# A change to a kernel

A Trainium2 kernel in raw Bass. Each change is traced through the code before it is run; then its result is given, and at the end why.

## The inputs

The reference program's inputs, by name, type and shape:

~~~text
x: float32 [4096, 128]
adj: float32 [4096, 4096]
L0_gnn_context: float32 [4096, 256]
L0_gnn_W_common: float32 [128, 256]
L0_gnn_w_left: float32 [128]
L0_gnn_b_left: float32 []
L0_gnn_w_right: float32 [128]
L0_gnn_b_right: float32 []
L0_ffn_Wr: float32 [128, 8]
L0_ffn_br: float32 [8]
L0_ffn_ln_g: float32 [8, 128]
L0_ffn_ln_b: float32 [8, 128]
L0_ffn_W1: float32 [8, 128, 512]
L0_ffn_b1: float32 [8, 512]
L0_ffn_W2: float32 [8, 512, 128]
L0_ffn_b2: float32 [8, 128]
~~~

## The kernel

This version passes the check below. Parts that the changes do not touch are left out, as marked.

~~~python
import concourse.bass as bass
from concourse import mybir
from contextlib import ExitStack
FP32 = mybir.dt.float32
FP32R = mybir.dt.float32r
U32 = mybir.dt.uint32
ALU = mybir.AluOpType
BF16 = mybir.dt.bfloat16
I32 = mybir.dt.int32
U8 = mybir.dt.uint8
ACT = mybir.ActivationFunctionType
AX_X = mybir.AxisListType.X
P = 128
N = 4096
D = 128
T = N // P
KC = 256 // P
IT = 4
G = T // IT
GI = IT * P
JC = 512
C = N // JC
# ... lines 23 to 25 left out
E = 8
H = 512
HB = H // P
DA = D + 1
SLOPE = 0.2
EPS = 1e-5
CT = 4
PAIRS = 4
XT = 8
# ... lines 35 to 39 left out
PW = D + 2
TR = 2 * P
REGION = N + TR
NT = 2 * N // TR + E - 1
EARLY = 16
OPENED = 32
LATE = 2 * E
UNROLL = 8
LAST = (NT - 1) // UNROLL
XS = 4
PADS = E * REGION
SPARE = NT - 2 * N // TR
class Count:
    def __init__(self, engine, sem):
        self.engine, self.sem, self.base, self.n = engine, sem, 0, 0
# ... lines 55 to 58 left out
    def mark(self, instruction):
        instruction.then_inc(self.sem, 1)
        self.n += 1
    def wait(self, but=0):
        self.engine.wait_ge(self.sem, self.base + self.n - but)
# ... lines 64 to 69 left out
def build(nc, x, adj, context, W_common, w_left, b_left, w_right, b_right,
          Wr, br, ln_g, ln_b, W1, b1, W2, b2, out):
    ctx = ExitStack()
    with ctx:
        def sb(name, shape, dt=FP32):
            return ctx.enter_context(nc.sbuf_tensor(name, shape, dt))
        def sem(name):
            return ctx.enter_context(nc.semaphore(name))
# ... lines 78 to 80 left out
        xt = sb("x_rows", [P, T, D])
# ... lines 82 to 88 left out
        ln_rows = sb("ln_and_b1_rows", [2 * E + E * HB, P])
        ln_cols = sb("ln_and_b1_columns", [P, 2 * E + E * HB])
        gcol, bcol, b1c = ln_cols[:, 0:E], ln_cols[:, E:2 * E], ln_cols[:, 2 * E:2 * E + E * HB]
        b2_row = sb("b2_row", [P, E * D])
# ... lines 93 to 98 stand in the diff
        wc_sb = sb("w_common", [P, KC * P])
        wlr = sb("w_left_right", [P, 2])
# ... lines 101 to 117 left out
        pm = sb("post_mean_scratch", [P, 2, 8, IT])
        y1 = sb("y1", [P, IT, D])
# ... lines 120 to 132 left out
        rden = sb("rden", [P, IT])
# ... lines 134 to 137 left out
        pay = sb("payload", [P, IT, 2, PW])
        padt = sb("padding", [P, 2 * E, PW])
        rows_of = sb("rows_per_expert", [P, E])
        full = sb("full_tiles", [P, 3, E])
        bounds = sb("tile_bounds", [P, 3 * E])
        starts = sb("tile_starts", [P, 3 * E])
        counts = sb("late_counts", [P, 2, LATE])
        past = sb("tiles_past", [P, LATE])
        upto = sb("up_to", [P, LATE, LATE])
# ... lines 147 to 160 left out
        w1e = sb("w1_of_tile", [P, 2, 2, H], FP32R)
        hT = sb("hidden_T", [P, 2, HB, TR])
        xs = sb("tile_rows", [P, XS, 2, PW])
        yb = sb("y_biased", [P, 2, 2, D])
        xT_hi = sb("tile_T_high", [P, 2, TR], FP32R)
        xT_lo = sb("tile_T_low", [P, 2, TR], FP32R)
        sb("rest_of_ring", [P, RING * IT * JC - 2 * 2 * H - 2 * HB * TR - XS * 2 * PW - 2 * 2 * TR - 2 * 2 * D])
        QT = T // 4
# ... lines 169 to 173 left out
        ps = ctx.enter_context(nc.psum_tensor("psum", [P, 8, 512], FP32))
        SUMS, TURN, Y_T, BETA = 0, 2, 6, 7
        MAXES = TURN + 1
        psH, psX, psY = 0, 4, (5, 7)
        ld_small, ld_x, ld_w1, ld_w2 = sem("ld_small"), [sem(f"ld_x{k}") for k in range(T // XT)], sem("ld_w1"), sem("ld_w2")
        ld_ctx = [sem(f"ld_ctx{k}") for k in range(T // CT)]
        ld_bias, ld_biases, ld_ln_rows = sem("ld_bias"), sem("ld_left_right_bias"), sem("ld_ln_rows")
        ln_cols_ps, ln_cols_ok, lefts = sem("ln_cols_ps"), sem("ln_cols_ok"), sem("lefts_done")
        adj_ld = [sem(f"adj_loaded{k}") for k in range(RING)]
        consts, rows_sb = sem("consts_ready"), sem("folded_rows_sb")
        dve_own, act_own, pool_own, pool_held = sem("dve_own"), sem("act_own"), sem("pool_own"), sem("pool_held")
        folded, folded_sb = sem("folded"), sem("folded_sb")
        ctxT_ps, ctxT_sb, ctxT_used = sem("ctxT_ps"), sem("ctxT_sb"), sem("ctxT_used")
        rowmax, maxes_ps, allmax, v_ready, beta_in, beta_ok = (
            sem(n) for n in ("rowmax", "row_maxima_everywhere", "allmax", "v_ready", "beta_in", "beta_row_ok"))
        brow_ps = sem("brow_ps")
        var_ready, rstd_ready = sem("var_ready"), sem("rstd_ready")
        tested_first, tested, turned, masked, p_free = (
            sem(n) for n in ("first_adj_tested", "adj_tested", "adj_turned", "masked", "p_free"))
        sums_free, first_sums = sem("sums_free"), sem("first_sums_done")
        y_ready, yT_ps, yT_sb, lg_ps, lg_in, lg_exp = (sem(n) for n in ("y_ready", "yT_ps", "yT_sb", "lg_ps", "lg_in", "lg_exp"))
        rden_ok, relu_ok, x_new, stats_ok, norm_ok = (sem(n) for n in ("rden_ok", "relu_ok", "x_new", "stats_ok", "norm_ok"))
        xn_ready, pay_ready, either_ok, rank_ps, slot_ok, scattered = (sem(n) for n in ("xn_ready", "pay_ready", "either_ok", "rank_ps", "slot_ok", "scattered"))
        lnb_ps, bias_ready, table_ok, pads_out = sem("lnb_ps"), sem("bias_ready"), sem("table_ok"), sem("pads_out")
# ... lines 198 to 204 stand in the diff
        h_ps, h_gelu, spares_set, spares_out = sem("h_ps"), sem("h_gelu"), sem("spares_set"), sem("spares_out")
        y_ps, y_added, y_gated, row_info = sem("y_ps"), sem("y_added"), sem("y_gated"), sem("row_info")
        sent = [sem(f"result_sent{k}") for k in range(UNROLL)]
        PIECES = ((0, 0, QT), (1, 0, QT), (2, 0, QT), (3, 0, QT // 2), (3, QT // 2, QT))
        res_ld, summed, stored = [sem(f"results_loaded{k}") for k in range(len(PIECES))], sem("summed"), sem("stored")
# ... lines 210 to 213 left out
        def wait_tested(engine, n):
            if n < EARLY_TESTS:
                engine.wait_ge(tested_first, n + 1)
            else:
                engine.wait_ge(tested, n - EARLY_TESTS + 1)
        def by_group(rows):
            return rows.rearrange("p (g i) d -> p g (i d)", i=IT)
        def steps(engine, body, before):
            for k in range(EARLY):
                for serve in before.get(k, ()):
                    serve()
                body(k // UNROLL, k % UNROLL)
            for serve in before.get(EARLY, ()):
                serve()
            with engine.Fori(EARLY // UNROLL, LAST) as h:
                for q in range(UNROLL):
                    body(h, q)
            for q in range(NT - UNROLL * LAST):
                for serve in before.get(UNROLL * LAST + q, ()):
                    serve()
                body(LAST, q)
# ... lines 235 to 240 left out
        def _(sp):
            def load(n):
                sp.dma_start(ring[:, n % RING], adj_v[n // C, n % C]).then_inc(adj_ld[n % RING], 16)
            def context_in(k):
                at = slice(CT * k, CT * (k + 1))
                sp.dma_start(by_group(ctx_sb[:, at]), context_v[:, k * CT // IT:(k + 1) * CT // IT]).then_inc(ld_ctx[k], 16)
            def x_in(k):
                at = slice(XT * k, XT * (k + 1))
# ... lines 249 to 259 left out
            for n in range(RING, G * C):
# ... lines 261 to 267 left out
                if n == 3 * C:
                    sp.wait_ge(ctxT_ps, PAIRS)
                    sp.wait_ge(lefts, 1)
                    sp.dma_start(w1.rearrange("p (e h) -> p e h", e=E), W1.rearrange("e d h -> d e h")).then_inc(ld_w1, 16)
                if n == 5 * C:
                    sp.wait_ge(lefts, 3)
                    sp.dma_start(w2.rearrange("p (e k d) -> p e k d", e=E, k=HB), W2.rearrange("e (k p) d -> p e k d", p=P)).then_inc(ld_w2, 16)
                wait_tested(sp, n - RING)
                load(n)
            def pads(e0, e1):
                sp.wait_ge(pads_known, 1)
                for e in range(e0, e1):
                    at = sp.value_load(pad_at[0:1, e:e + 1], min_val=e * REGION, max_val=e * REGION + N)
                    sp.dma_start(routed_rows[bass.ds(at, TR)].rearrange("(a p) w -> p a w", p=P), padt[:, 2 * e:2 * e + 2]).then_inc(pads_out, 16)
            def all_rows_out():
                sp.wait_ge(pads_out, 16 * E)
                sp.wait_ge(table_ok, 2)
                sp.wait_ge(scattered, 16 * 2 * T)
            wait_tested(sp, G * C - 1)
            sp.wait_ge(early_out, 1)
            sp.wait_ge(table_ok, 1)
            def rows_in(h, q):
                if not (isinstance(h, int) and UNROLL * h + q < XS):
# ... lines 291 to 297 stand in the diff
                for o in range(2):
                    sp.dma_start(res[k][:, o, t0:t1],
                                 results[o * N:(o + 1) * N].rearrange("(p t) d -> p t d", p=P)[:, QT * k + t0:QT * k + t1]).then_inc(res_ld[n], 16)
            def piece_out(n):
                k, t0, t1 = PIECES[n]
                sp.wait_ge(summed, n + 1)
                sp.dma_start(out_v[:, (QT * k + t0) // IT:(QT * k + t1) // IT], by_group(res[k][:, 0, t0:t1])).then_inc(stored, 16)
            for q in range(UNROLL):
                sp.wait_ge(sent[q], 32 * (OPENED // UNROLL))
# ... lines 307 to 309 left out
            for q in range(UNROLL):
                sp.wait_ge(sent[q], 32 * ((NT - q + UNROLL - 1) // UNROLL))
# ... lines 312 to 315 left out
            sp.wait_ge(stored, 16 * len(PIECES))
        @block.gpsimd
        def _(pool):
# ... lines 319 to 358 left out
            def x_moments(k):
                pool.wait_ge(x_stats, k + 1)
                at = slice(XT * k, XT * (k + 1))
# ... lines 362 to 372 left out
            def post_moments(g, k):
                pool.wait_ge(stats_ok, 2 * g + (k + 1))
                moments([post_stats[:, k, :, n] for n in range(6)], [pm[:, k, n] for n in range(8)], IT, norm_ok, 4 * g + 2 * k)
# ... lines 376 to 409 left out
            def low_w1(e):
                at = slice(e * H, (e + 1) * H)
                pool.wait_ge(w1_high, e + 1)
                nc.gpsimd.tensor_tensor(w1[:, at], w1[:, at], w1_hi[:, at], ALU.subtract).then_inc(w1_split, 1)
            def last_power(k):
                pool.wait_ge(last_var, k + 1)
                nc.gpsimd.tensor_tensor(pm[:, k, 6], pm[:, k, 3], half[:, 0:IT], ALU.pow).then_inc(norm_ok, 2)
            x_moments(2)
            x_moments(3)
            pool.dma_start(wr_sb[:], Wr).then_inc(ld_bias, 16)
            pool.dma_start(ln_rows[0:E], ln_g).then_inc(ld_ln_rows, 16)
            pool.dma_start(ln_rows[E:2 * E], ln_b).then_inc(ld_ln_rows, 16)
            pool.dma_start(ln_rows[2 * E:2 * E + E * HB], b1.rearrange("e (j p) -> (e j) p", p=P)).then_inc(ld_ln_rows, 16)
            pool.dma_start(br_row[:], br.rearrange("(a e) -> a e", a=1).broadcast_to([P, E])).then_inc(ld_bias, 16)
            pool.dma_start(b2_row[:], b2.rearrange("(a e) d -> a (e d)", a=1).broadcast_to([P, E * D])).then_inc(ld_bias, 16)
            for g in range(G - 1):
                post(g)
            scatter(G - 2, 0)
            scatter(G - 2, 1)
# ... lines 429 to 435 stand in the diff
            def last_rows():
                destinations(G - 1, G - 1 + ROWS_AT)
                scatter(G - 1, 0)
                scatter(G - 1, 1)
            def last_rows_too():
                scatter(G - 1, 2)
                scatter(G - 1, 3)
            def send(h, q):
                pool.wait_ge(y_gated, UNROLL * h + (q + 1))
                carry_wait(UNROLL * h + (q + G - (1 if isinstance(h, int) and UNROLL * h + q < ROWS_AT else 0)))
# ... lines 446 to 452 stand in the diff
            def test(n):
                act.wait_ge(adj_ld[n % RING], 16 * (n // RING + 1))
                if n >= RING:
                    act.wait_ge(turned, n - RING + 1)
                for k in range(2):
                    at = slice(k * IT // 2, (k + 1) * IT // 2)
# ... lines 459 to 466 left out
            nc.scalar.activation(wrows[:, 1], ps[:, 4, 0:KC * P], ACT.Copy).then_inc(rows_sb, 1)
            for n in range(PAIRS):
# ... lines 469 to 471 left out
                nc.scalar.activation(ctxT[:, n % 2], ps[:, 5 + n % 2], ACT.Copy).then_inc(ctxT_sb, 1)
            act.wait_ge(folded, 3)
            nc.scalar.activation(wrows[:, 0], ps[:, 2, 0:KC * P], ACT.Copy).then_inc(rows_sb, 1)
            act.wait_ge(allmax, 1)
            nc.scalar.activation(xh[:, :, D], lr[:, 1], ACT.Exp, bias=rmax[:, 3:4], scale=SLOPE).then_inc(v_ready, 1)
            nc.scalar.activation(wv[:], lr[:, 1], ACT.Exp, bias=rmax[:, 2:3], scale=1.0 - SLOPE).then_inc(v_ready, 1)
            def beta_exp(g):
# ... lines 479 to 481 left out
                nc.scalar.activation(beta_row[:, g % 2], ps[:, BETA], ACT.Exp, scale=SLOPE - 1.0).then_inc(beta_ok, 1)
            def save_sums(g):
                for k, (s, n) in enumerate(((first_sums, g + 1), (p_free, (g + 1) * NB))):
                    act.wait_ge(s, n)
                    nc.scalar.activation(gsum[:, 2 * k:2 * k + 2].rearrange("p b d -> p (b d)"),
                                         ps[:, SUMS + k, 0:2 * DA], ACT.Copy).then_inc(sums_free, 1)
            def post_relu(g):
                act.wait_ge(rden_ok, g + 1)
# ... lines 490 to 500 stand in the diff
                last.then_inc(y_ready, 1)
# ... lines 502 to 512 stand in the diff
                own(last)
                nc.scalar.activation(pay[:, :, 1, 0:D], pay[:, :, 0, 0:D], ACT.Copy).then_inc(xn_ready, 1)
            def post_exp(g):
                act.wait_ge(lg_in, g + 1)
                nc.scalar.activation(lg[:], lgs[:], ACT.Exp).then_inc(lg_exp, 1)
            def normal_x(k):
                act.wait_ge(x_norm_ok, 2 * k)
                for t in range(XT * k, XT * (k + 1)):
                    nc.scalar.activation(xh[:, t, 0:D], xt[:, t], ACT.Identity, scale=ms[:, 6, t:t + 1], bias=ms[:, 7, t:t + 1]).then_inc(xh_ok, 1)
            def scale_w1(e):
                act.wait_ge(lnb_ps, e + 1)
                at = slice(e * H, (e + 1) * H)
                nc.scalar.activation(w1[:, at], w1[:, at], ACT.Copy, scale=gcol[:, e:e + 1]).then_inc(w1_scaled, 1)
            def high_w1(e):
                act.wait_ge(w1_scaled, e + 1)
# ... lines 528 to 533 stand in the diff
            def first_group():
                for n in (1, 2):
                    test(n)
# ... lines 537 to 544 left out
                for n in range(7, C + TEST_AHEAD):
                    test(n)
            def group(g):
                for c in range(C):
                    if g * C + c + TEST_AHEAD < G * C:
# ... lines 550 to 555 stand in the diff
                        beta_exp(g + 1)
                    if c >= 6 and 0 <= 2 * (g - W1_GROUP) + c - 6 < E:
                        scale_w1(2 * (g - W1_GROUP) + c - 6)
                        high_w1(2 * (g - W1_GROUP) + c - 6)
            beta_exp(0)
# ... lines 561 to 567 stand in the diff
                act.wait_ge(x_turned, UNROLL * h + (q + 1))
                nc.scalar.activation(xT_hi[:, q % 2], ps[:, psX, 0:TR], ACT.Copy).then_inc(xT_sb, 1)
            def gelu(h, q):
                e = act.value_load(table[0:1, 0, bass.ds(UNROLL * h + q, 1)], min_val=0, max_val=E - 1)
                if not (isinstance(h, int) and UNROLL * h + q < 2):
# ... lines 573 to 579 stand in the diff
                act.wait_ge(y_added, UNROLL * h + (q + 1))
                for a in range(2):
                    last = nc.scalar.activation(yo[:, q, a], yb[:, q % 2, a], ACT.Copy, scale=gq[:, q, a:a + 1])
                last.then_inc(y_gated, 1)
# ... lines 584 to 590 stand in the diff
                if exists(h, q + 2):
# ... lines 592 to 601 stand in the diff
        @block.vector
        def _(dve):
            own = Count(dve, dve_own)
            def centre(a, n):
# ... lines 606 to 613 left out
                nc.vector.tensor_scalar(m[4], m[0], 1.0 / D, EPS, ALU.mult, ALU.add).then_inc(var_ready, 1)
            dve.wait_ge(folded, 2)
            nc.vector.tensor_copy(wck[:].rearrange("p k o -> p (k o)"), ps[:, 1, 0:2 * KC]).then_inc(folded_sb, 1)
# ... lines 617 to 630 left out
            def test(n):
                dve.wait_ge(adj_ld[n % RING], 16 * (n // RING + 1))
                for k in range(2):
                    at = slice(k * IT // 2, (k + 1) * IT // 2)
# ... lines 635 to 640 left out
            def left_of(t):
# ... lines 642 to 644 left out
                if t % XT == XT - 1:
                    at = slice(t + 1 - XT, t + 1)
# ... lines 647 to 674 left out
            def post_sums(g):
                dve.wait_ge(sums_free, 2 * g + 2)
                nc.vector.reciprocal(rden[:], gsum[:, :, D]).then_inc(rden_ok, 1)
# ... lines 678 to 687 left out
            def post_logits(g):
                dve.wait_ge(lg_ps, g + 1)
                own.mark(nc.vector.tensor_tensor(lg[:], ps[:, Y_T, 0:IT * E].rearrange("p (i e) -> p i e", i=IT),
                                                 br_row[:].unsqueeze(1).broadcast_to([P, IT, E]), ALU.add))
# ... lines 692 to 706 left out
            def post_chosen(g):
                dve.wait_ge(norm_ok, 4 * g + 3)
                own.wait()
# ... lines 710 to 712 left out
                nc.vector.tensor_tensor(either[:], chosen[:, :, 0], chosen[:, :, 1], ALU.add).then_inc(either_ok, 1)
                own.mark(nc.vector.tensor_tensor(pay[:, :, :, D + 1], top[:, :, 0:2],
                                                 rtop[:].unsqueeze(2).broadcast_to([P, IT, 2]), ALU.mult))
            def post_slots(g):
# ... lines 717 to 720 left out
                own.mark(nc.vector.tensor_tensor(picked[:], chosen[:], place[:].unsqueeze(2).broadcast_to([P, IT, 2, E]), ALU.mult))
            def post_slots_out(g):
                own.wait()
                own(nc.vector.tensor_reduce(slotf[:], picked[:], AX_X, ALU.add))
                nc.vector.tensor_copy(slot[:], slotf[:]).then_inc(slot_ok, 1)
            def fold_b1(e):
# ... lines 727 to 736 stand in the diff
                v = [post_stats[:, k, :, n] for n in range(6)]
                m = [pm[:, k, n] for n in range(8)]
                own.mark(nc.vector.tensor_tensor(m[0], v[1], v[4], ALU.add))
                own.mark(nc.vector.tensor_tensor(m[1], v[1], v[4], ALU.subtract))
                own(nc.vector.tensor_tensor(m[2], v[2], v[5], ALU.add))
                own.mark(nc.vector.tensor_scalar(m[5], m[0], -0.5, None, ALU.mult))
                own(nc.vector.tensor_tensor(m[3], m[1], m[1], ALU.mult))
                own(nc.vector.scalar_tensor_tensor(m[4], m[3], D / 4.0, m[2], ALU.mult, ALU.add))
                nc.vector.tensor_scalar(m[3], m[4], 1.0 / D, EPS, ALU.mult, ALU.add).then_inc(last_var, 1)
# ... lines 746 to 752 stand in the diff
            def count_tiles(over):
                own.wait()
                own.mark(nc.vector.tensor_scalar(tiles_i[:, 0], rows_of[:], float(over), None, ALU.add))
            def shift_tiles():
                own.wait()
                own.mark(nc.vector.tensor_scalar(tiles_i[:, 1], tiles_i[:, 0], TR.bit_length() - 1, None, ALU.logical_shift_right))
            def tiles_to(to):
                own.wait()
                own.mark(nc.vector.tensor_copy(to, tiles_i[:, 1]))
            def up_to(each, n):
                own.wait()
                own.mark(nc.vector.tensor_tensor(sums_upto[:, 0:n, 0:n], each.unsqueeze(1).broadcast_to([P, n, n]), upto[:, 0:n, 0:n], ALU.mult))
            def sum_up_to(to, n):
                own.wait()
                own.mark(nc.vector.tensor_reduce(to, sums_upto[:, 0:n, 0:n], AX_X, ALU.add))
            def skip_of_early():
                own.wait()
                own.mark(nc.vector.tensor_scalar(full[:, 2], full[:, 0], -float(TR), float(REGION), ALU.mult, ALU.add))
            def early_left():
                own.wait()
                own.mark(nc.vector.tensor_tensor(taken[:, 0], full[:, 0], full[:, 1], ALU.subtract))
            def early_left_too():
                own.wait()
                own.mark(nc.vector.tensor_scalar(taken[:, 1], taken[:, 0], float(EARLY), None, ALU.add))
            def take_early():
# ... lines 778 to 781 left out
            def compare_tiles(ends, m, n):
                own.wait()
                own.mark(nc.vector.tensor_tensor(cmp_of(0, m, n), kk[:, 0:n].unsqueeze(1).broadcast_to([P, m, n]),
                                                 ends.unsqueeze(2).broadcast_to([P, m, n]), ALU.is_ge))
            def compare_skips(skips, m, n):
                own.wait()
                own.mark(nc.vector.tensor_tensor(cmp_of(1, m, n), cmp_of(0, m, n), skips.unsqueeze(2).broadcast_to([P, m, n]), ALU.mult))
            def sum_compared(m, n):
                own.wait()
                for k in range(2):
                    own.mark(nc.vector.tensor_reduce(tab[:, k, 0:n], cmp_of(k, m, n).rearrange("p e n -> p n e"), AX_X, ALU.add))
            def fill_table(k0, n, expert):
                own.wait()
                own.mark(nc.vector.scalar_tensor_tensor(tab[:, 2, 0:n], kk[:, 0:n], float(TR), tab[:, 1, 0:n], ALU.mult, ALU.add))
                own.mark(nc.vector.tensor_scalar(table[:, 0, k0:k0 + n], tab[:, expert, 0:n], float(E - 1), None, ALU.min))
            def fill_early():
# ... lines 798 to 808 stand in the diff
                        22: post_logits, 23: post_logits_max, 25: post_top, 26: post_which, 27: post_chosen,
                        30: post_slots, 31: post_slots_out}
            LN_STATS = {0: 8, 1: 12, 6: 16, 7: 20, 12: 24, 13: 28}
            def turned_mask(b):
                return ps[:, TURN + b // JB % RING].bitcast(U8).rearrange("p (i k) -> p k i", k=JB)[:, b % JB]
            LEFT_AT = (1, 5, 7, 9, 14, 16, 17, 21)
            def group(g):
                for b in range(NB):
                    B = g * NB + b
                    if g == 0:
                        if b < XT:
                            normal(b)
                        if b in LN_STATS:
                            stats_of(LN_STATS[b])
                    elif b in services:
                        services[b](g - 1)
                    if g < 3 and (b >= 16 if g == 0 else b in LEFT_AT):
                        if g == 0 and b % 2 == 0:
                            left_of(XT + (b - 16) // 2)
                        if g:
                            left_of(XT * (g + 1) + LEFT_AT.index(b))
                    if g == G - 1 and b in early_table:
                        early_table[b]()
                    if b == 28 and 0 <= g - W1_GROUP < E // 2:
                        fold_b1(2 * (g - W1_GROUP))
                    if b % JB == 0:
                        dve.wait_ge(turned, B // JB + 1)
                    if b == 0:
                        dve.wait_ge(beta_ok, g + 1)
                    if B >= DEEP:
# ... lines 839 to 851 stand in the diff
                count_rows()
                count_tiles(TR - 1)
                shift_tiles()
                tiles_to(bounds[:, 2 * E:3 * E])
            def late_counts():
                own.wait()
# ... lines 858 to 865 left out
            def compare_last():
                compare_tiles(past[:], LATE, NT - EARLY)
                compare_skips(counts[:, 1], LATE, NT - EARLY)
            def sum_last():
# ... lines 870 to 873 left out
            def fill_last():
# ... lines 875 to 878 left out
            def fetch_w1(h, q):
                e = dve.value_load(table[0:1, 0, bass.ds(UNROLL * h + q, 1)], min_val=0, max_val=E - 1)
                if not (isinstance(h, int) and UNROLL * h + q < 2):
                    dve.wait_ge(h_ps, UNROLL * h + (q - 1))
                nc.vector.tensor_copy(w1e[:, q % 2, 0], w1_hi[:, bass.ds(e * H, H)])
                nc.vector.tensor_copy(w1e[:, q % 2, 1], w1[:, bass.ds(e * H, H)]).then_inc(w1_there, 1)
            def low_part(h, q):
                dve.wait_ge(xT_sb, UNROLL * h + (q + 1))
                nc.vector.tensor_tensor(xT_lo[:, q % 2], ps[:, psX, 0:TR], xT_hi[:, q % 2].bitcast(FP32), ALU.subtract).then_inc(x_low, 1)
            def info(h, q):
                if not (isinstance(h, int) and h == 0):
                    dve.wait_ge(sent[q], 32 * h)
                dve.wait_ge(xs_ld[q % XS], 16 * (UNROLL // XS) * h + 16 * (q // XS + 1))
                nc.vector.tensor_copy(dq[:, q], xs[:, q % XS, :, D])
                nc.vector.tensor_copy(gq[:, q], xs[:, q % XS, :, D + 1]).then_inc(row_info, 1)
            def out_y(h, q):
                e = dve.value_load(table[0:1, 0, bass.ds(UNROLL * h + q, 1)], min_val=0, max_val=E - 1)
                dve.wait_ge(y_ps, UNROLL * h + (q + 1))
                if not (isinstance(h, int) and UNROLL * h + q < 2):
# ... lines 898 to 912 stand in the diff
                    out_y(*shifted(h, q, -1))
                if exists(h, q + 2):
                    fetch_w1(*shifted(h, q, 2))
# ... lines 916 to 926 stand in the diff
                own.mark(nc.vector.tensor_tensor(res[k][:, 0, t0:t1], res[k][:, 0, t0:t1], res[k][:, 1, t0:t1], ALU.add))
            def add_rows(n):
                k, t0, t1 = PIECES[n]
# ... lines 930 to 939 stand in the diff
        def _(pe):
            pe.wait_ge(ld_small, 3 * 16)
            def folded_row(o):
                nc.tensor.matmul(ps[:, 2 + 2 * o, 0:KC * P], wlr[:, o:o + 1].broadcast_to([P, P]), wc_sb[:],
# ... lines 944 to 950 left out
            pe.wait_ge(consts, 2)
# ... lines 952 to 995 left out
            def add_up(g, b):
# ... lines 997 to 1002 left out
                for i in range(IT):
                    if b == 0 and i % 2 == 0 and g:
                        pe.wait_ge(sums_free, 2 * (g - 1) + (i // 2 + 1))
                    at = ps[:, SUMS + i // 2, (i % 2) * DA:(i % 2 + 1) * DA]
# ... lines 1007 to 1011 left out
            def post_T(g):
                pe.wait_ge(y_ready, g + 1)
                for i in range(IT):
                    last = nc.tensor.transpose(ps[:, Y_T, i * P:(i + 1) * P], y1[:, i], ident[:])
                last.then_inc(yT_ps, 1)
            def post_logits(g):
                pe.wait_ge(yT_sb, g + 1)
                for i in range(IT):
                    last = nc.tensor.matmul(ps[:, Y_T, i * E:(i + 1) * E], yT[:, i * P:(i + 1) * P], wr_sb[:], start=True, stop=True)
                last.then_inc(lg_ps, 1)
            def post_ranks(g):
                pe.wait_ge(either_ok, g + 1)
                at = ps[:, Y_T, 64:64 + (IT + 1) * E]
                nc.tensor.matmul(at[:, 0:IT * E], before[:], either[:].rearrange("p i e -> p (i e)"), start=True, stop=False,
                                 skip_group_check=True)
                for k in range(1, IT + 1):
                    last = nc.tensor.matmul(at[:, k * E:(IT + 1) * E], onesb[:], either[:, 0:IT + 1 - k].rearrange("p i e -> p (i e)"),
                                            start=False, stop=(k == IT), skip_group_check=True)
                last.then_inc(rank_ps, 1)
            def fold(e):
                if e == 0:
                    pe.wait_ge(ld_w1, 16)
                for j in range(HB):
# ... lines 1035 to 1040 stand in the diff
                        turn((g * NB + b + AHEAD) // JB)
                    add_up(g, b)
                    if g:
                        if b == 16:
                            post_T(g - 1)
                        if b == 18:
                            post_logits(g - 1)
                        if b == 27:
                            post_ranks(g - 1)
                    if g == 2 and b == 2:
                        pe.wait_ge(beta_ok, g + 1)
                        pe.wait_ge(ld_ln_rows, 3 * 16)
                        rows = 2 * E + E * HB
                        nc.tensor.transpose(ps[:, BETA, 0:rows], ln_rows[:], ident[0:rows, 0:rows]).then_inc(ln_cols_ps, 1)
                    if b == 10 and g < G - 1:
                        beta_rows(g + 1)
                    if b in (21, 22) and 0 <= g - W1_GROUP < E // 2:
# ... lines 1058 to 1063 stand in the diff
            pe.wait_ge(rows_sb, 2)
# ... lines 1065 to 1088 stand in the diff
                if not (isinstance(h, int) and UNROLL * h + q < 2):
                    pe.wait_ge(y_added, UNROLL * h + (q - 1))
                for a in range(2):
                    for j in range(HB):
                        last = nc.tensor.matmul(ps[:, psY[q % 2], a * D:(a + 1) * D], hT[:, q % 2, j, a * P:(a + 1) * P],
                                                w2[:, bass.ds(e * H + j * D, D)], start=(j == 0), stop=(j == HB - 1))
# ... lines 1095 to 1102 stand in the diff
                if exists(h, q + 2):
                    rows_T(*shifted(h, q, 2))
# ... lines 1105 to 1111 stand in the diff
        'L0_gnn_b_right', 'L0_ffn_Wr', 'L0_ffn_br', 'L0_ffn_ln_g', 'L0_ffn_ln_b', 'L0_ffn_W1', 'L0_ffn_b1',
        'L0_ffn_W2', 'L0_ffn_b2']
# ... lines 1114 to 1129 left out
~~~

## The check

Each version is built for the chip and then run in the instruction-level simulator with its race detector on. The run must end, and the outputs must be finite and agree with the reference within bounds. A version can fail by a data race, a semaphore race, a deadlock, NaN or inf, wrong values, a read of memory that it has not written, or a refusal by the build. The simulator fills memory that was never written with NaN and refuses most reads of bytes that still belong to an earlier tile.

## Change 1, to the kernel above

~~~diff
--- before.py
+++ after.py
@@ -93,6 +93,7 @@
         pbuf = sb("p_buf", [P, DEEP, GI])
         gsum = sb("graph_sums", [P, IT, DA])
         ident = sb("ident", [P, P])
+        warm = sb("warm", [P, 1])
         ones = sb("ones", [P, P])
         onesb = sb("ones_bf16", [P, P], BF16)
         before = sb("before", [P, P], BF16)
@@ -198,7 +199,7 @@
         xs_ld = [sem(f"rows_loaded{k}") for k in range(XS)]
         x_turned, xT_sb = sem("x_turned"), sem("xT_sb")
         w1_high, w1_split, x_low = sem("w1_high"), sem("w1_split"), sem("x_low")
-        w1_there, last_var, last_bias = sem("w1_there"), sem("last_var"), sem("last_bias")
+        w1_there, last_var = sem("w1_there"), sem("last_var")
         w1_scaled, pads_known = sem("w1_scaled"), sem("pads_known")
         early_out = sem("early_rows_out")
         x_stats, x_norm_ok, xh_first, xh_ok = sem("x_stats"), sem("x_norm_ok"), sem("xh_first"), sem("xh_ok")
@@ -291,7 +292,7 @@
                     sp.wait_ge(row_info, UNROLL * h + (q + 1 - XS))
                 at = sp.value_load(table[0:1, 1, bass.ds(UNROLL * h + q, 1)], min_val=0, max_val=PADS + (SPARE - 1) * TR)
                 sp.dma_start(xs[:, q % XS], routed_rows[bass.ds(at, TR)].rearrange("(a p) w -> p a w", p=P)).then_inc(xs_ld[q % XS], 16)
-            steps(sp, rows_in, {12: (lambda: pads(0, 3),), 13: (lambda: pads(3, 6),), 14: (lambda: pads(6, E),),
+            steps(sp, rows_in, {13: (lambda: pads(0, 3),), 14: (lambda: pads(3, 6),), 15: (lambda: pads(6, E),),
                                 EARLY: (all_rows_out,)})
             def piece_in(n):
                 k, t0, t1 = PIECES[n]
@@ -429,7 +430,7 @@
             last_power(0)
             scatter(G - 2, 2)
             scatter(G - 2, 3)
-            ROWS_AT = 5
+            ROWS_AT = 8
             def second_power():
                 pool.wait_ge(scattered, 16 * 2 * IT * (G - 1))
                 last_power(1)
@@ -446,7 +447,7 @@
                 for a in range(2):
                     pool.indirect_dma_start(out=results, out_offset=bass.IndirectOffsetOnAxis(ap=dq[:, q, a:a + 1], axis=0),
                                             in_=yo[:, q, a], in_offset=None).then_inc(sent[q], 16)
-            steps(pool, send, {2: (second_power,), ROWS_AT: (last_rows,), ROWS_AT + 1: (last_rows_too,)})
+            steps(pool, send, {1: (second_power,), ROWS_AT: (last_rows,), ROWS_AT + 1: (last_rows_too,)})
         @block.scalar
         def _(act):
             own = Count(act, act_own)
@@ -490,11 +491,8 @@
                 for i in range(IT):
                     last = nc.scalar.activation(y1[:, i], gsum[:, i, 0:D], ACT.Relu, scale=rden[:, i:i + 1])
                 last.then_inc(relu_ok, 1)
-            def post_norm(g, last=False):
-                if last:
-                    act.wait_ge(last_bias, 1)
-                else:
-                    act.wait_ge(norm_ok, 4 * g + 2)
+            def post_norm(g):
+                act.wait_ge(norm_ok, 4 * g + 2)
                 for i in range(IT):
                     last = nc.scalar.activation(y1[:, i], xt[:, bass.ds(IT * g + i, 1)].rearrange("p a d -> p (a d)"), ACT.Identity,
                                                 scale=pm[:, 0, 6, i:i + 1], bias=pm[:, 0, 7, i:i + 1])
@@ -502,11 +500,8 @@
             def post_T(g):
                 act.wait_ge(yT_ps, g + 1)
                 nc.scalar.activation(yT[:], ps[:, Y_T], ACT.Copy).then_inc(yT_sb, 1)
-            def post_tokens(g, last=False):
-                if last:
-                    act.wait_ge(last_bias, 2)
-                else:
-                    act.wait_ge(norm_ok, 4 * g + 4)
+            def post_tokens(g):
+                act.wait_ge(norm_ok, 4 * g + 4)
                 for i in range(IT):
                     last = nc.scalar.activation(pay[:, i, 0, 0:D], y1[:, i], ACT.Identity,
                                                 scale=pm[:, 1, 6, i:i + 1], bias=pm[:, 1, 7, i:i + 1])
@@ -528,6 +523,8 @@
                 at = slice(e * H, (e + 1) * H)
                 nc.scalar.activation(w1_hi[:, at].bitcast(FP32R), w1[:, at], ACT.Copy).then_inc(w1_high, 1)
             services = {0: (save_sums,), 1: (post_relu,), 3: (post_norm,), 4: (post_T,), 5: (post_exp,), 6: (post_tokens,)}
+            def gelu_table():
+                nc.scalar.activation(warm[:], ident[:, 0:1], ACT.Gelu)
             def ln_columns():
                 act.wait_ge(ln_cols_ps, 1)
                 nc.scalar.activation(ln_cols[:], ps[:, BETA, 0:2 * E + E * HB], ACT.Copy).then_inc(ln_cols_ok, 1)
@@ -550,6 +547,8 @@
                         test(g * C + c + TEST_AHEAD)
                     for serve in services.get(c, ()):
                         serve(g - 1)
+                    if g == G - 1 and c == 6:
+                        gelu_table()
                     if g == 2 and c == 1:
                         ln_columns()
                     if c == 3 and g < G - 1:
@@ -561,7 +560,6 @@
             first_group()
             for g in range(1, G):
                 group(g)
-            save_sums(G - 1)
             def turn_out(h, q):
                 if not (isinstance(h, int) and UNROLL * h + q < 2):
                     act.wait_ge(h_ps, UNROLL * h + (q - 1))
@@ -573,7 +571,7 @@
                     act.wait_ge(y_ps, UNROLL * h + (q - 1))
                 act.wait_ge(h_ps, UNROLL * h + (q + 1))
                 for j in range(HB):
-                    last = nc.scalar.activation(hT[:, q % 2, j], ps[:, psH + 2 * (q % 2) + j // 2, (j % 2) * TR:(j % 2 + 1) * TR],
+                    last = nc.scalar.activation(hT[:, q % 2, j], ps[:, psH + 2 * ((q + 1) % 2) + j // 2, (j % 2) * TR:(j % 2 + 1) * TR],
                                                 ACT.Gelu, bias=b1c[:, bass.ds(e * HB + j, 1)])
                 last.then_inc(h_gelu, 1)
             def gate(h, q):
@@ -584,7 +582,7 @@
             act.wait_ge(bias_ready, E // 2)
             act.wait_ge(table_ok, 1)
             turn_out(0, 0)
-            post_relu(G - 1)
+            save_sums(G - 1)
             turn_out(0, 1)
             def step(h, q):
                 gelu(h, q)
@@ -592,10 +590,8 @@
                     turn_out(*shifted(h, q, 2))
                 if exists(h, q - 1):
                     gate(*shifted(h, q, -1))
-            between = {2: (lambda: post_norm(G - 1, last=True),),
-                       3: (lambda: post_T(G - 1),),
-                      5: (lambda: post_exp(G - 1),),
-                      6: (lambda: post_tokens(G - 1, last=True),),
+            between = {4: (lambda: post_T(G - 1),),
+                      7: (lambda: post_exp(G - 1),),
                       EARLY: (lambda: act.wait_ge(table_ok, 2),)}
             steps(act, step, between)
             gate((NT - 1) // UNROLL, (NT - 1) % UNROLL)
@@ -727,10 +723,31 @@
                 dve.wait_ge(lnb_ps, e + 2)
                 at = slice(e * HB, (e + 2) * HB)
                 nc.vector.tensor_tensor(b1c[:, at], b1c[:, at], ps[:, BETA, at], ALU.add).then_inc(bias_ready, 1)
-            def post_x(g):
-                dve.wait_ge(relu_ok, g + 1)
-                rows = slice(IT * g, IT * (g + 1))
+            def last_relu():
+                dve.wait_ge(xn_ready, G - 1)
+                dve.wait_ge(x_new, G - 1)
+                dve.wait_ge(yT_ps, G - 1)
+                own.wait()
+                for i in range(IT):
+                    own.mark(nc.vector.tensor_scalar(y1[:, i], gsum[:, i, 0:D], rden[:, i:i + 1], 0.0, ALU.mult, ALU.max))
+            def last_x():
+                own.wait()
+                rows = slice(IT * (G - 1), IT * G)
                 nc.vector.tensor_tensor(xt[:, rows], xt[:, rows], y1[:], ALU.add).then_inc(x_new, 1)
+            def last_norm():
+                own.wait()
+                for i in range(IT):
+                    last = nc.vector.tensor_scalar(y1[:, i], xt[:, IT * (G - 1) + i], pm[:, 0, 6, i:i + 1], pm[:, 0, 7, i:i + 1],
+                                                   ALU.mult, ALU.add)
+                last.then_inc(y_ready, 1)
+            def last_tokens():
+                own.wait()
+                for i in range(IT):
+                    own.mark(nc.vector.tensor_scalar(pay[:, i, 0, 0:D], y1[:, i], pm[:, 1, 6, i:i + 1], pm[:, 1, 7, i:i + 1],
+                                                     ALU.mult, ALU.add))
+            def last_tokens_too():
+                own.wait()
+                nc.vector.tensor_copy(pay[:, :, 1, 0:D], pay[:, :, 0, 0:D]).then_inc(xn_ready, 1)
             def post_moments(g, k):
                 post_stats_of(g, k, 0)
                 post_stats_of(g, k, 2)
@@ -746,7 +763,7 @@
             def post_bias(g, k):
                 m = [pm[:, k, n] for n in range(8)]
                 dve.wait_ge(norm_ok, 4 * g + (2 * k + 2))
-                nc.vector.tensor_tensor(m[7], m[5], m[6], ALU.mult).then_inc(last_bias, 1)
+                own.mark(nc.vector.tensor_tensor(m[7], m[5], m[6], ALU.mult))
             def count_rows():
                 own.wait()
                 own.mark(nc.vector.tensor_tensor(rows_of[:], carry[:], region0[:], ALU.subtract))
@@ -798,11 +815,11 @@
                 own.wait()
                 nc.vector.tensor_copy(table[:, 1, 0:EARLY], tab[:, 2, 0:EARLY]).then_inc(table_ok, 1)
             early_table = {1: count_rows, 2: lambda: count_tiles(0), 3: shift_tiles, 5: lambda: tiles_to(full[:, 0]),
-                           6: lambda: count_tiles(TR - 1), 7: shift_tiles, 8: lambda: tiles_to(bounds[:, E:2 * E]),
-                           9: lambda: up_to(full[:, 0], E), 10: lambda: sum_up_to(full[:, 1], E), 11: skip_of_early,
-                           14: early_left, 15: early_left_too, 16: take_early, 17: lambda: compare_tiles(full[:, 1], E, EARLY),
-                           18: lambda: compare_skips(full[:, 2], E, EARLY), 21: lambda: sum_compared(E, EARLY),
-                           24: lambda: fill_table(0, EARLY, 0), 28: fill_early}
+                           6: lambda: up_to(full[:, 0], E), 7: lambda: sum_up_to(full[:, 1], E), 8: skip_of_early,
+                           9: lambda: compare_tiles(full[:, 1], E, EARLY), 10: lambda: compare_skips(full[:, 2], E, EARLY),
+                           11: lambda: sum_compared(E, EARLY), 14: lambda: fill_table(0, EARLY, 0), 15: fill_early,
+                           16: lambda: count_tiles(TR - 1), 17: shift_tiles, 18: lambda: tiles_to(bounds[:, E:2 * E]),
+                           21: early_left, 24: early_left_too, 28: take_early}
             services = {4: post_sums,
                         12: lambda g: post_stats_of(g, 0, 0), 13: lambda g: post_stats_of(g, 0, 2),
                         19: lambda g: post_stats_of(g, 1, 0), 20: lambda g: post_stats_of(g, 1, 2),
@@ -839,13 +856,9 @@
                         dve.wait_ge(p_free, B + 1 - DEEP)
                     nc.vector.scalar_tensor_tensor(pbuf[:, b % DEEP], beta_row[:, g % 2], wv[:, b:b + 1],
                                                    turned_mask(b), ALU.max, ALU.mult).then_inc(masked, 1)
+                    if g == G - 1 and b == 29:
+                        first_w1()
             dve.wait_ge(v_ready, 2)
-            for g in range(G):
-                if g == 1:
-                    dve.wait_ge(ld_bias, 3 * 16)
-                    dve.wait_ge(consts, 10)
-                group(g)
-            post_sums(G - 1)
             def count_last():
                 own.wait()
                 nc.vector.tensor_copy(pad_at[:], carry[:]).then_inc(pads_known, 1)
@@ -898,15 +911,21 @@
                     dve.wait_ge(y_gated, UNROLL * h + (q - 1))
                 nc.vector.tensor_tensor(yb[:, q % 2], ps[:, psY[q % 2], 0:2 * D].rearrange("p (a d) -> p a d", a=2),
                                         b2_row[:, bass.ds(e * D, D)].unsqueeze(1).broadcast_to([P, 2, D]), ALU.add).then_inc(y_added, 1)
-            wait_tested(dve, G * C - 1)
-            dve.wait_ge(table_ok, 1)
-            dve.wait_ge(w1_split, E)
-            fetch_w1(0, 0)
+            def first_w1():
+                wait_tested(dve, G * C - 1)
+                dve.wait_ge(table_ok, 1)
+                dve.wait_ge(w1_split, E)
+                fetch_w1(0, 0)
+            for g in range(G):
+                if g == 1:
+                    dve.wait_ge(ld_bias, 3 * 16)
+                    dve.wait_ge(consts, 10)
+                group(g)
             low_part(0, 0)
-            post_x(G - 1)
             fetch_w1(0, 1)
+            post_sums(G - 1)
             low_part(0, 1)
-            post_moments(G - 1, 0)
+            last_relu()
             def step(h, q):
                 info(h, q)
                 if exists(h, q - 1):
@@ -916,11 +935,12 @@
                     low_part(*shifted(h, q, 2))
             def serve(*at):
                 return [lambda b=b: services[b](G - 1) for b in at]
-            between = {2: (lambda: post_bias(G - 1, 0),), 3: (lambda: post_moments(G - 1, 1),),
-                      4: serve(22, 23), 5: (lambda: post_bias(G - 1, 1), *serve(25, 26, 27)), 6: serve(30, 31),
-                      7: (count_last,), 8: (late_counts,), 9: (compare_last,),
-                       10: (sum_last,), 11: (fill_last,),
-                       NT - 2: (lambda: add_pair(0),), NT - 1: (lambda: add_rows(0),)}
+            between = {1: (last_x,), 2: (lambda: post_moments(G - 1, 0),), 3: (lambda: post_bias(G - 1, 0), last_norm),
+                       4: (lambda: post_moments(G - 1, 1),), 6: (*serve(22, 23), lambda: post_bias(G - 1, 1)), 7: (last_tokens,),
+                       8: (*serve(25, 26), last_tokens_too), 9: serve(27), 10: serve(30, 31),
+                      11: (count_last,), 12: (late_counts,), 13: (compare_last,),
+                       14: (sum_last, fill_last),
+                      NT - 2: (lambda: add_pair(0),), NT - 1: (lambda: add_rows(0),)}
             def add_pair(n):
                 k, t0, t1 = PIECES[n]
                 dve.wait_ge(res_ld[n], 32)
@@ -930,10 +950,8 @@
                 own.wait()
                 nc.vector.tensor_tensor(res[k][:, 0, t0:t1], res[k][:, 0, t0:t1], xt[:, QT * k + t0:QT * k + t1], ALU.add).then_inc(summed, 1)
             steps(dve, step, between)
-            add_pair(1)
-            add_rows(1)
             out_y(LAST, NT - UNROLL * LAST - 1)
-            for n in range(2, len(PIECES)):
+            for n in range(1, len(PIECES)):
                 add_pair(n)
                 add_rows(n)
         @block.tensor
@@ -1035,6 +1053,26 @@
                     last = nc.tensor.matmul(ps[:, BETA, e * HB + j:e * HB + j + 1],
                                             w1[:, e * H + j * P:e * H + (j + 1) * P], bcol[:, e:e + 1], start=True, stop=True)
                 last.then_inc(lnb_ps, 1)
+            def rows_T(h, q):
+                pe.wait_ge(xs_ld[q % XS], 16 * (UNROLL // XS) * h + 16 * (q // XS + 1))
+                if not (isinstance(h, int) and UNROLL * h + q < 1):
+                    pe.wait_ge(x_low, UNROLL * h + q)
+                for a in range(2):
+                    last = nc.tensor.transpose(ps[:, psX, a * P:(a + 1) * P], xs[:, q % XS, a, 0:D], ident[:])
+                last.then_inc(x_turned, 1)
+            def up(h, q):
+                pe.wait_ge(w1_there, UNROLL * h + (q + 1))
+                pe.wait_ge(x_low, UNROLL * h + (q + 1))
+                if not (isinstance(h, int) and UNROLL * h + q < 2):
+                    pe.wait_ge(h_gelu, UNROLL * h + (q - 1))
+                if isinstance(h, int) and UNROLL * h + q == 1:
+                    pe.wait_ge(sums_free, 2 * G)
+                for j in range(HB):
+                    at = ps[:, psH + 2 * ((q + 1) % 2) + j // 2, (j % 2) * TR:(j % 2 + 1) * TR]
+                    for n, (part, rows) in enumerate(((0, xT_hi), (0, xT_lo), (1, xT_hi))):
+                        last = nc.tensor.matmul(at, w1e[:, q % 2, part, j * P:(j + 1) * P], rows[:, q % 2],
+                                                start=(n == 0), stop=(n == 2))
+                last.then_inc(h_ps, 1)
             def group(g):
                 for b in range(NB):
                     if (b + AHEAD) % JB == 0 and g * NB + b + AHEAD < G * NB:
@@ -1058,6 +1096,8 @@
                         if b == 21 and g < G - 1:
                             pe.wait_ge(beta_ok, g + 2)
                         fold(2 * (g - W1_GROUP) + b - 21)
+                    if g == G - 1 and b == 29:
+                        rows_T(0, 0)
             pe.wait_ge(rowmax, 1)
             nc.tensor.transpose(ps[:, MAXES, 0:P], rmax[:, 0:1].broadcast_to([P, P]), ident[:]).then_inc(maxes_ps, 1)
             beta_rows(0)
@@ -1065,24 +1105,6 @@
             turn(0)
             for g in range(G):
                 group(g)
-            def rows_T(h, q):
-                pe.wait_ge(xs_ld[q % XS], 16 * (UNROLL // XS) * h + 16 * (q // XS + 1))
-                if not (isinstance(h, int) and UNROLL * h + q < 1):
-                    pe.wait_ge(x_low, UNROLL * h + q)
-                for a in range(2):
-                    last = nc.tensor.transpose(ps[:, psX, a * P:(a + 1) * P], xs[:, q % XS, a, 0:D], ident[:])
-                last.then_inc(x_turned, 1)
-            def up(h, q):
-                pe.wait_ge(w1_there, UNROLL * h + (q + 1))
-                pe.wait_ge(x_low, UNROLL * h + (q + 1))
-                if not (isinstance(h, int) and UNROLL * h + q < 2):
-                    pe.wait_ge(h_gelu, UNROLL * h + (q - 1))
-                for j in range(HB):
-                    at = ps[:, psH + 2 * (q % 2) + j // 2, (j % 2) * TR:(j % 2 + 1) * TR]
-                    for n, (part, rows) in enumerate(((0, xT_hi), (0, xT_lo), (1, xT_hi))):
-                        last = nc.tensor.matmul(at, w1e[:, q % 2, part, j * P:(j + 1) * P], rows[:, q % 2],
-                                                start=(n == 0), stop=(n == 2))
-                last.then_inc(h_ps, 1)
             def down(h, q):
                 e = pe.value_load(table[0:1, 0, bass.ds(UNROLL * h + q, 1)], min_val=0, max_val=E - 1)
                 pe.wait_ge(h_gelu, UNROLL * h + (q + 1))
@@ -1095,8 +1117,6 @@
                 last.then_inc(y_ps, 1)
             pe.wait_ge(ld_w2, 16)
             pe.wait_ge(table_ok, 1)
-            pe.wait_ge(sums_free, 2 * G)
-            rows_T(0, 0)
             rows_T(0, 1)
             up(0, 0)
             def step(h, q):
@@ -1105,7 +1125,7 @@
                 if exists(h, q + 1):
                     up(*shifted(h, q, 1))
                 down(h, q)
-            between = {3: (lambda: post_T(G - 1),), 4: (lambda: post_logits(G - 1),), 6: (lambda: post_ranks(G - 1),),
+            between = {4: (lambda: post_T(G - 1),), 5: (lambda: post_logits(G - 1),), 10: (lambda: post_ranks(G - 1),),
                       EARLY - 1: (lambda: pe.wait_ge(table_ok, 2),)}
             steps(pe, step, between)
 _INS = ['x', 'adj', 'L0_gnn_context', 'L0_gnn_W_common', 'L0_gnn_w_left', 'L0_gnn_b_left', 'L0_gnn_w_right',
~~~

### Trace

1. Hunks in order.
 - `warm` [P,1] is added and `last_bias` goes.
 - SP: `pads` moves from 12–14 to 13–15.
 - Pool: `ROWS_AT` 5→8 and `second_power` 2→1.
 - Scalar: `post_norm` and `post_tokens` lose the `last` form; `gelu_table` is added at g=7, c=6. `save_sums(G-1)` moves behind `turn_out(0, 0)`, and `post_relu(G-1)` goes. `gelu` reads banks by `(q + 1) % 2`.
 - Vector: `post_x` is replaced by `last_relu`, `last_x`, `last_norm`, `last_tokens` and `last_tokens_too`. `post_bias` marks `dve_own`. `early_table` is reordered, `first_w1` runs at b=29, and `between` is rescheduled.
 - PE: `rows_T(0, 0)` moves to b=29 of the last group. `up` uses banks by `(q+1)%2`, with the `sums_free` wait only at tile 1. The post services move.

2. Do the early transposes hit a live bank? With SUMS in 0–1, TURN starting at 2, Y_T=6 and BETA=7, the turned banks are 2–5. With JB=4, b=24–27 sits in bank 4 and b=28–31 in bank 5. `rows_T(0, 0)` writes psX=4 after `add_up(g, 29)`, which consumes mask 29; DVE's masks 24–27 are earlier in its queue. Bank 4 is idle. The exact wait inside `add_up` is left out.

3. Banks of `up`. Tile 0 uses 2 and 3, last read by masks 16–23; `up(0, 0)` waits `x_low` 1, which DVE raises after its whole last group. Tile 1 uses 0 and 1, which `save_sums(G - 1)` reads; `pe.wait_ge(sums_free, 2 * G)` is at exactly that tile. `gelu` uses the same parity. Bank 5 for `down(0, 0)` also follows `x_low`. This closes.

4. Does the start deadlock? PE at b=29 needs `xs_ld[0]`, so SP needs `early_out` and `table_ok` 1; the latter comes from `fill_early` at b=15. DVE at b=29 needs `w1_split` = 8 before it reaches services 30 and 31 of group 6. Pool's `post`, and the calls of `low_w1` and of `early_out`, are left out, so whether any sits behind group 6's slots cannot be settled. Pool's scatters of group 6 are printed after the `post` loop, which leaves room for both to be earlier. No fault is shown.

5. Scalar after the group: `turn_out(0, 0)` needs `x_turned` 1, available from PE's b=29. Then `save_sums` needs `p_free`, which needs DVE masks 30 and 31 and PE's last sums; neither waits on Scalar there. DVE's `low_part(0, 0)` needs `xT_sb` 1, already raised. `post_sums` then waits `sums_free` 16. No cycle.

6. Steps 1–6. Pool stops at `last_power(0)` until DVE's `post_moments(G - 1, 0)` before body 2. DVE body 1 needs tile 3's rows, which SP loads without a `row_info` wait (XS=4). DVE step 3 waits `norm_ok` 30, given by that power. Pool's `second_power` before `send(1)` waits group 6's scatters and `last_var` 2, from DVE step 4. DVE step 6 waits `norm_ok` 32. No send is needed in between, as `info` waits on `sent` only from h=1.

7. Steps 8–16. `last_rows` comes before `send(8)` and needs slots from DVE step 10. DVE bodies 8–10 need `sent[0..2]` = 32, from sends 0–2; body 15 needs send 7, still before `ROWS_AT`. `post_ranks` at PE 10 needs `either_ok` from DVE 9; DVE 10 needs its rank. PE body 9 needs `x_low` 11, given by `low_part(10)` in DVE body 8. `pads` before SP 13 needs DVE step 11, whose predecessor body 10 needs tile 12; SP issues tile 12 before the pads. This closes with nothing to spare.

8. Payload. `last_tokens` overwrites `pay`, which group 6's scatter DMAs read. `post_bias(G - 1, 1)` at step 6 waits `norm_ok` 32, and Pool raises that after `pool.wait_ge(scattered, 16 * 2 * IT * (G - 1))`. Closed. `xn_ready` and `y_ready` now have two incrementers; `dve.wait_ge(xn_ready, G - 1)` orders Scalar's last increment of both before DVE's.

9. The early table. `full[:, 0]` is written at 5, used at 6–8; `fill_early` at 15; `count_tiles(TR - 1)` at 16 reuses `tiles_i`; `take_early` at 28 follows 18–24. Each helper opens with `own.wait()`. `gelu_table` writes an otherwise unused buffer from `ident`. `dma` loads and `PIECES` from 1 keep the piece set.

10. `last_relu` reads `gsum`, `rden` and writes `y1`. For `y1`, `xn_ready`, `x_new` and `yT_ps` cover group 6's readers. For `gsum`, `post_sums` waited `sums_free` 16. Who orders `rden`? The writer is
 `nc.vector.reciprocal(rden[:], gsum[:, :, D]).then_inc(rden_ok, 1)`
 which raises `rden_ok`, not `dve_own`. The old reader, Scalar's `post_relu`, opened with `act.wait_ge(rden_ok, g + 1)`. The new reader is
 `nc.vector.tensor_scalar(y1[:, i], gsum[:, i, 0:D], rden[:, i:i + 1], 0.0, ...)`
 and `last_relu` has no wait on `rden_ok`.

11. Is there an indirect order? `own.wait()` waits for marked instructions; on the printed lines the latest marks precede the reciprocal. Lines 678 onward are left out, so a later mark inside `post_sums` is not excluded, though none is printed. `low_part(0, 1)` stands between and waits `xT_sb` 2; that comes from `turn_out(0, 1)`, whose transposes wait `x_low` 1, raised before `post_sums`. None of these follows the reciprocal. `xn_ready`, `x_new` and `yT_ps` at G-1 are older still.

12. Does the Vector queue's own order suffice? The Trainium skill's VectorE page says the drain between operations does not make a same-engine read-after-write safe, and names a [P,1] statistic used as the next per-partition scalar. It also reports that one intervening operation removed the stale read on silicon, and `low_part(0, 1)` is one. But the detector judges by waits: in this kernel every other dependent Vector pair has `own.wait()`, even in `early_table`, where a mask instruction always stands between. So the pair reciprocal→`rden[:, i:i + 1]` has no semaphore order.

13. Other new same-engine chains: `last_x` waits the relu marks; `last_norm` waits `post_bias`'s mark; `last_tokens` likewise; the copy in `last_tokens_too` waits the token marks. Only `rden` lacks its wait.

14. Weighing. The certain feature on every schedule is the unwaited `rden` read at the end of the Vector preamble, before any tile step. The b=29 waits on hidden Pool lines are a possible hang, ranked lower. If the detector accepts an intervening operation as order, or hidden lines mark the reciprocal, the version would pass. The forecast is a data race on `rden`.

Verdict before the run: it fails with a data race (chance of passing: 39 in 100).

### Result

The version failed with a data race.

~~~text
RaceCondition: Single-core race (core 0)
READ(rden) without proper synchronization with prior op WRITE(rden) which is DVE instruction #652, but this READ is only synchronized with DVE instructions through #649.
Prior Instruction I-5166 : DVE Reciprocal wait:S[sums_free]>=16 out=[dt.float32@rden_set:[[4, 128], [1, 4]]] in=[dt.float32@graph_sums_set+128:[[516, 128], [129, 4]]]  update:S[rden_ok]++1
Current Instruction I-5173 : DVE TensorScalarPtr wait:S[dve_own]>=293 out=[dt.float32@y1_set:[[512, 128], [1, 128]]] in=[dt.float32@graph_sums_set:[[516, 128], [1, 128]], dt.float32@rden_set:[[4, 128], [1, 1]], 0] op0=AluOpType.mult reverse0=False op1=AluOpType.max reverse1=False apply_transpose=False is_tensor_scalar_addr=False is_scalar_tensor_tensor=False is_tensor_tensor_scan=False negate_second_output=False  update:S[dve_own]++1
~~~

## Trying a fix

Steps 10 to 12 found it: Reciprocal #652 writes `rden` and raises only `rden_ok`; `TensorScalarPtr` in `last_relu` waits `dve_own` 293, and is synchronized only through #649. The new reader needs the last count of `rden_ok`, G, as its removed Scalar counterpart had.

~~~diff
--- before.py
+++ after.py
@@ -725,4 +725,5 @@
                 nc.vector.tensor_tensor(b1c[:, at], b1c[:, at], ps[:, BETA, at], ALU.add).then_inc(bias_ready, 1)
             def last_relu():
+                dve.wait_ge(rden_ok, G)
                 dve.wait_ge(xn_ready, G - 1)
                 dve.wait_ge(x_new, G - 1)
~~~

`post_sums` raises `rden_ok` once for each of the G groups, and its last call stands before `last_relu` in the Vector queue, so the wait is exact and cannot deadlock. The printed chains after it have their waits. What remains are faults hidden so far: waits inside `post_stats_of` on `x_new` and `y_ready`, likely but left out, and the tight order of steps 8 to 14. These weigh less than the closed fault. Chance of passing: 77 in 100.

The patched version passed the check.

The pass confirms that `dve.wait_ge(rden_ok, G)` closes the race; the patched version was not run on a chip. It cures the fault and undoes no hunk. No other hunk was tested alone.

## Why change 1 failed

A read is ordered after a compute instruction's write by a wait on a semaphore that the write raises, or on one that a later compute instruction of the same engine raises, or, for a read on the write's own engine, by an explicit drain; the detector's message applies this within one engine too. Before the change `act.wait_ge(rden_ok, g + 1)` in Scalar's `post_relu` gave that order.

On a chip the harm is unclear. The Trainium skill's VectorE page says the drain does not make a same-engine read-after-write safe, and one of its stale cases is a [P,1] scalar operand. It also says that one intervening DVE operation removed the staleness in measurement, and `low_part(0, 1)` stands between. The rule deciding the result is the detector's, from the message: queue order on DVE does not count.

The trace in hindsight. Step 10 found the missing wait, and steps 11 and 12 followed it to the failure. Step 12 is false in "every other dependent Vector pair has `own.wait()`": the printed `info` and `out_y` rewrite `dq`, `gq` and `yb` with no `own.wait()`, behind waits on `sent` and `y_gated` instead. Step 6 is false in "No send is needed in between": `second_power` stands behind `send(0)` in Pool's queue, and that send waits `y_gated` 1. This makes no cycle on the printed lines, because `out_y` of tile 0 is already in DVE body 1. The failing run settles step 11's doubt: no mark in the left-out lines of `post_sums` covers the reciprocal. Steps 2 and 4 rested on left-out lines (`add_up`'s wait, Pool's `post`). The patched version keeps `first_w1` and `rows_T(0, 0)` at b=29 and passed, so neither a race on bank 4 nor step 4's possible hang occurred.

To carry over. When work moves from one engine to the engine that produces its operand, check that the new reader still waits on the semaphore the producer raises, or on one that a later compute instruction of that engine raises, or stands behind an explicit drain; a wait on the engine's own counter reaches only as far as the last instruction that incremented that counter.
